# A change to a kernel

A Trainium2 kernel in Tile. Each change is traced through the code before it is run; then its result is given, and at the end why.

## The kernel

This version passes the check below. Lines that stand in the diff are not repeated here, as marked.

~~~python
from contextlib import ExitStack
import numpy as np
import concourse.bacc as bacc
import concourse.bass as bass
import concourse.tile as tile
from concourse import mybir
from concourse._compat import with_exitstack
from concourse.bass_utils import run_bass_kernel_spmd
# ... lines 9 to 14 stand in the diff
AF = mybir.ActivationFunctionType
ALU = mybir.AluOpType
AX = mybir.AxisListType
P = 128
C = 256
CK = C // P
BLK = 512
TT = BLK // P
D0 = 64
NH = 16
DK = 16
HG = 4
NG = NH // HG
# ... lines 28 to 33 stand in the diff
    tc: tile.TileContext,
    x_in: bass.AP,
    wqk0T: bass.AP,
    bqk0: bass.AP,
    wv0T: bass.AP,
    bv0: bass.AP,
    wo0T: bass.AP,
    bo0: bass.AP,
    wfT: bass.AP,
    bf: bass.AP,
    wqkv1T: bass.AP,
    wo1T: bass.AP,
    wrT: bass.AP,
    wkT: bass.AP,
    wvT: bass.AP,
    mu: bass.AP,
    cosd: bass.AP,
    sind: bass.AP,
    out: bass.AP,
):
    nc = tc.nc
    B, T, _ = x_in.shape
# ... lines 56 to 62 stand in the diff
    pav = ctx.enter_context(tc.tile_pool(name="pav", bufs=2, space=PSUM))
    ident = const.tile([P, P], F32, name="ident")
    make_identity(nc, ident)
    ident_b = const.tile([P, P], BF16, name="ident_b")
    make_identity(nc, ident_b)
    ident_h = const.tile([P, P], F16, name="ident_h")
# ... lines 69 to 80 stand in the diff
        return t
    def load_row(ap, name, cols):
        t = const.tile([P, cols], F32, name=name)
        nc.sync.dma_start(t, ap.partition_broadcast(P))
        return t
    def load_x(b, qb):
        t = work.tile([P, TT, C], F32, tag="x", name=f"x_{b}_{qb}", bufs=3)
        nc.sync.dma_start(
            t, x_in[b, qb * BLK : (qb + 1) * BLK, :].rearrange("(t p) c -> p t c", p=P)
        )
# ... lines 91 to 99 stand in the diff
    bf_bc = load_row(bf, "bf_bc", C)
    wo0 = const.tile([D0 + 1, C + 1], F32, name="wo0")
    nc.gpsimd.memset(wo0, 0.0)
    nc.gpsimd.memset(wo0[D0 : D0 + 1, C : C + 1], 1.0)
    nc.sync.dma_start(wo0[:D0, :C], wo0T)
    wqkv1 = load_w(wqkv1T, "wqkv1", 3 * C)
    wo1 = load_w(wo1T, "wo1", C)
    wr = load_w(wrT, "wr", C)
    wk = load_w(wkT, "wk", C)
    wv = load_w(wvT, "wv", C)
    mu_sb = const.tile([P, 2, CK], F32, name="mu_sb")
    nc.sync.dma_start(mu_sb, mu)
    omu_sb = const.tile([P, 2, CK], F32, name="omu_sb")
    nc.vector.tensor_scalar(omu_sb, mu_sb, -1.0, 1.0, ALU.mult, ALU.add)
    cos_sb = const.tile([P, T // P, DK // 2], F32, name="cos_sb")
    nc.sync.dma_start(cos_sb, cosd)
    sin_sb = const.tile([P, T // P, DK // 2], F32, name="sin_sb")
    nc.sync.dma_start(sin_sb, sind)
    nsin_sb = const.tile([P, T // P, DK // 2], F32, name="nsin_sb")
# ... lines 119 to 125 stand in the diff
    )
    nc.vector.tensor_scalar(wcf, wcf, 448.0, -448.0, ALU.min, ALU.max)
    nc.vector.tensor_scalar(
        wce.bitcast(I32), wcf.bitcast(I32), 0x7F800000, None, ALU.bitwise_and
    )
    nc.vector.tensor_scalar(wcm, wce, 2.0**-6, 1.5 * 2.0**20, ALU.max, ALU.mult)
    nc.vector.tensor_tensor(wcf, wcf, wcm, ALU.add)
# ... lines 133 to 169 stand in the diff
            for t in range(TT):
                nc.tensor.transpose(
                    pt[:, k, t * P : (t + 1) * P], src[:, t, k * P : (k + 1) * P], ident
# ... lines 173 to 273 stand in the diff
                nc.tensor.matmul(
                    av[: D0 + 1, c0:], v0[kt // TT][:, kt % TT, :], pT[:, j, c0:],
# ... lines 276 to 289 stand in the diff
                o = po[:, t - t0, :]
                nc.tensor.matmul(
                    o[:, : C + 1], cx[:, t * P : (t + 1) * P], wo0, start=True, stop=True
                )
                rs = small.tile([P, 1], F32, tag="rs0", name=f"rs_{tag}_{t}")
                nc.vector.reciprocal(rs, o[:, C : C + 1])
# ... lines 296 to 477 stand in the diff
        nc.vector.tensor_tensor(
# ... lines 479 to 502 stand in the diff
                nc.vector.scalar_tensor_tensor(
# ... lines 504 to 509 stand in the diff
            for k in range(CK):
                nc.tensor.matmul(
                    pk[:, d, :], wk[:, k, d * P : (d + 1) * P], xk[:, k, :],
                    start=(k == 0), stop=(k == CK - 1),
                )
# ... lines 515 to 525 stand in the diff
        nc.vector.tensor_tensor(sg, po.rearrange("p a n -> p (a n)"), sg, ALU.mult)
        xf = x.rearrange("p t c -> p (t c)")
        nc.gpsimd.tensor_tensor(xf, xf, sg, ALU.add)
# ... lines 529 to 546 stand in the diff
    )
    ang = np.outer(np.arange(T, dtype=np.float32), theta.astype(np.float32))
    lay = lambda a: np.ascontiguousarray(
        a.astype(np.float32).reshape(T // P, P, DK // 2).transpose(1, 0, 2)
    )
    return lay(np.cos(ang)), lay(np.sin(ang))
def kernel(**inputs):
    a = {n: np.asarray(v) for n, v in inputs.items()}
    x = a["L0_attn_y_all"]
    B, T, _ = x.shape
    cos, sin = _rope_tables(T)
    def T_(*names):
        return np.concatenate([a[n].T for n in names], axis=1)
# ... lines 560 to 567 stand in the diff
        "bo0": a["L0_attn_bo"],
        "wfT": T_("L0_ffn_weight"),
        "bf": a["L0_ffn_bias"],
        "wqkv1T": T_("L1_attn_W_Q", "L1_attn_W_K", "L1_attn_W_V"),
        "wo1T": T_("L1_attn_W_O"),
        "wrT": T_("L1_ffn_W_r"),
        "wkT": T_("L1_ffn_W_k"),
        "wvT": T_("L1_ffn_W_v"),
        "mu": np.stack([cols(a["L1_ffn_mu_r"]), cols(a["L1_ffn_mu_k"])], axis=1),
        "cosd": cos,
        "sind": sin,
    }
    nc = bacc.Bacc("TRN2", target_bir_lowering=False, num_devices=1)
    arrays, args = {}, []
    for name, v in given.items():
        v = np.ascontiguousarray(v)
        arrays[f"in_{name}"] = v
        args.append(
            nc.dram_tensor(
                f"in_{name}", v.shape, mybir.dt.from_np(v.dtype), kind="ExternalInput"
            ).ap()
        )
    args.append(nc.dram_tensor("out_y", (B, T, C), F32, kind="ExternalOutput").ap())
    with tile.TileContext(nc) as tc:
        seq_kernel(tc, *args)
    r = run_bass_kernel_spmd(nc, [arrays], core_ids=[0])
    return r.results[0]["out_y"]
~~~

## The check

Each version is built for the chip and then run in the instruction-level simulator with its race detector on. The run must end, and the outputs must be finite and agree with the reference within bounds. A version can fail by a data race, a semaphore race, a deadlock, NaN or inf, wrong values, a read of memory that it has not written, or a refusal by the build. The simulator fills memory that was never written with NaN and refuses most reads of bytes that still belong to an earlier tile. Tile gives a tile its slot at its first write; tiles of one tag take their slots in the order in which the code first writes them, while other ready work may be reordered; a deadlock over slots is found when the kernel is built. The race detector takes semaphore waits and drains, with what follows from them, as order. Queue order serves between TensorE's matmuls and transposes, except in the row-tile case below; on another engine it does not order a compute instruction's write after an earlier compute instruction's read, whatever the distance. It also counts as data races, when nothing orders them, two engines on one PSUM bank and 32-partition quadrant, reads included; two matmuls from different row tiles of one tiling mode into one bank and quadrant; and two Pool instructions in which different Q7 cores both read or both write the same 16 partitions, the cores being counted from each operand's start partition. A wait on an engine's compute instruction covers its earlier compute instructions. Most reads of SBUF or PSUM bytes last written under another tensor's name are refused, padding included.

## Change 1, to the kernel above

~~~diff
--- before.py
+++ after.py
@@ -9,6 +9,7 @@
 from concourse.masks import make_causal_mask, make_identity
 F32 = mybir.dt.float32
 F16 = mybir.dt.float16
+F32R = mybir.dt.float32r
 BF16 = mybir.dt.bfloat16
 FP8 = mybir.dt.float8e4
 I32 = mybir.dt.int32
@@ -28,6 +29,29 @@
 SLOT = 32
 LN_EPS = 1e-5
 NEG = -1e30
+W2, W4, PT = 8, 5, 4
+def weave(main, *sides):
+    gen, n = main
+    done = [0] * len(sides)
+    live = [True] * len(sides)
+    step = 0
+    for _ in gen:
+        step += 1
+        for i, (g, m, over) in enumerate(sides):
+            want = -(-m * step // max(over, 1))
+            while live[i] and done[i] < want:
+                try:
+                    next(g)
+                except StopIteration:
+                    live[i] = False
+                done[i] += 1
+    for i, (g, _, _) in enumerate(sides):
+        if live[i]:
+            for _ in g:
+                pass
+def chain(*gens):
+    for g in gens:
+        yield from g
 @with_exitstack
 def seq_kernel(
     ctx: ExitStack,
@@ -56,7 +80,7 @@
     NB = T // BLK
     PSUM = bass.MemoryType.PSUM
     const = ctx.enter_context(tc.tile_pool(name="const", bufs=1))
-    kv = ctx.enter_context(tc.tile_pool(name="kv", bufs=NB))
+    kv = ctx.enter_context(tc.tile_pool(name="kv", bufs=NB + 1))
     work = ctx.enter_context(tc.tile_pool(name="work", bufs=2))
     small = ctx.enter_context(tc.tile_pool(name="small", bufs=4))
     ps = ctx.enter_context(tc.tile_pool(name="ps", bufs=3, space=PSUM))
@@ -69,12 +93,8 @@
     make_identity(nc, ident_h)
     mask_b = const.tile([P, P], BF16, name="mask_b")
     make_causal_mask(nc, mask_b, mask_val=NEG)
-    maskT_b = const.tile([P, P], BF16, name="maskT_b")
-    nc.gpsimd.memset(maskT_b, 0.0)
-    nc.gpsimd.affine_select(
-        out=maskT_b, in_=maskT_b, pattern=[[1, P]], compare_op=ALU.is_ge,
-        fill=NEG, base=0, channel_multiplier=-1,
-    )
+    mhalf = const.tile([P, TT], F32, name="mhalf")
+    nc.gpsimd.memset(mhalf, -0.5)
     def load_w(ap, name, cols):
         t = const.tile([P, CK, cols], F32, name=name)
         nc.sync.dma_start(t, ap.rearrange("(k p) n -> p k n", p=P))
@@ -91,9 +111,9 @@
         return t
     order = [(b, qb) for b in range(B) for qb in range(NB)]
     xs = {order[0]: load_x(*order[0])}
-    wqk0 = load_w(wqk0T, "wqk0", 2 * D0)
+    wqk0 = load_w(wqk0T, "wqk0", 4 * D0)
     wv0 = load_w(wv0T, "wv0", D0)
-    bqk = const.tile([P, 1], F32, name="bqk")
+    bqk = const.tile([P, 2], F32, name="bqk")
     nc.sync.dma_start(bqk, bqk0)
     bv_bc = load_row(bv0, "bv_bc", D0)
     bo_bc = load_row(bo0, "bo_bc", C)
@@ -119,7 +139,7 @@
     nc.vector.tensor_scalar_mul(nsin_sb, sin_sb, -1.0)
     wf16 = const.tile([P, CK, C], F16, name="wf16")
     wcf, wce, wcm = (
-        work.tile([P, CK * C], F32, tag="w2", name=f"wc{i}", bufs=6) for i in range(3)
+        work.tile([P, CK * C], F32, tag="w2", name=f"wc{i}", bufs=W2) for i in range(3)
     )
     nc.sync.dma_start(
         wcf.rearrange("p (k n) -> p k n", k=CK), wfT.rearrange("(k p) n -> p k n", p=P)
@@ -133,37 +153,42 @@
     nc.vector.tensor_tensor(
         wf16.rearrange("p k n -> p (k n)"), wcf, wcm, ALU.subtract
     )
-    NPAD = 2
     pads = []
-    for i in range(NPAD):
-        t = const.tile([P, 2 * NH, SLOT], F32, name=f"pad{i}")
-        nc.gpsimd.memset(t, 0.0)
-        nc.gpsimd.memset(t[:, NH:, DK : DK + 1], 1.0)
+    for i in range(3):
+        t = const.tile([P, TT, HG, SLOT], F32R, name=f"pad{i}")
+        nc.gpsimd.memset(t.bitcast(F32), 0.0)
         pads.append(t)
+    ones = const.tile([P, P], F32R, name="ones")
+    nc.gpsimd.memset(ones.bitcast(F32), 0.0)
+    for h in range(HG):
+        nc.gpsimd.memset(ones[h * SLOT : h * SLOT + 2, :].bitcast(F32), 1.0)
     def sc_tile(name, dtype=F32):
         return ps.tile([P, 2, BLK], dtype, tag="sc", name=name)
+    def bank(name):
+        return pav.tile([P, BLK], F32, tag="av", name=name)
+    def half(name, dtype=F32):
+        return work.tile([P, BLK], dtype, tag="w2", name=name, bufs=W2)
     def layernorm(x, dst, tag):
         mv = small.tile([P, TT, 2], F32, tag="mv", name=f"mv_{tag}")
         for t in range(TT):
             st = small.tile([P, 6], F32, tag="st", name=f"st_{tag}_{t}")
             nc.vector.bn_stats(st, x[:, t, :])
             nc.vector.bn_aggr(mv[:, t, :], st)
+            if t == 1:
+                yield
         v = small.tile([P, TT], F32, tag="v", name=f"v_{tag}")
-        nc.vector.tensor_scalar_add(v, mv[:, :, 1], LN_EPS)
-        s = small.tile([P, TT], F32, tag="s", name=f"s_{tag}")
-        nc.scalar.activation(s, v, AF.Sqrt)
+        nc.gpsimd.tensor_scalar(v, mv[:, :, 1], LN_EPS, None, ALU.add)
         y = small.tile([P, TT], F32, tag="y", name=f"y_{tag}")
-        nc.vector.reciprocal(y, s)
-        a = small.tile([P, TT], F32, tag="a", name=f"a_{tag}")
-        nc.vector.tensor_tensor(a, v, y, ALU.mult)
-        nc.vector.tensor_tensor(a, a, y, ALU.mult)
-        nc.vector.tensor_scalar(a, a, -0.5, 1.5, ALU.mult, ALU.add)
-        nc.vector.tensor_tensor(y, y, a, ALU.mult)
+        nc.gpsimd.tensor_tensor(y, v, mhalf, ALU.pow)
+        yield
         for t in range(TT):
             nc.vector.tensor_scalar(
                 dst[:, t, :], x[:, t, :], mv[:, t, 0:1], y[:, t : t + 1],
                 ALU.subtract, ALU.mult, saturate=False,
             )
+            if t == 1:
+                yield
+        yield
     def transposed(src, dst, tag):
         pt = sc_tile(f"pt_{tag}")
         for k in range(CK):
@@ -173,101 +198,119 @@
                 )
         nc.vector.tensor_copy(dst[:, 0, :], pt[:, 0, :])
         nc.scalar.copy(dst[:, 1, :], pt[:, 1, :])
+        yield
     def w4(name, dtype=F32):
-        return work.tile([P, CK * BLK], dtype, tag="w4", name=name, bufs=6)
+        return work.tile([P, CK * BLK], dtype, tag="w4", name=name, bufs=W4)
     def w4n(name):
         return w4(name).rearrange("p (t c) -> p t c", t=TT)
     def w4t(name):
         return w4(name).rearrange("p (k n) -> p k n", k=CK)
-    def norm_t(x, tag):
-        xn = w4n(f"xn_{tag}")
-        layernorm(x, xn, tag)
-        xT = w4t(f"xT_{tag}")
-        transposed(xn, xT, tag)
-        return xT
     def token_mm(dst, lhsT, w, t):
         for k in range(CK):
             nc.tensor.matmul(
                 dst, lhsT[:, k, t * P : (t + 1) * P], w[:, k, :],
                 start=(k == 0), stop=(k == CK - 1),
             )
+    def shift_rows(nm, pad, heads, name):
+        hi, lo = pad[:, :, :heads, 0], pad[:, :, :heads, 1]
+        nc.vector.tensor_copy(hi, nm)
+        nc.vector.tensor_tensor(lo, nm, hi.bitcast(F32), ALU.subtract)
+        pt = bank(f"pt_{name}")
+        for t in range(TT):
+            nc.tensor.transpose(
+                pt[:, t * P : (t + 1) * P],
+                pad[:, t, :, :].rearrange("p h s -> p (h s)").bitcast(F32), ident,
+            )
+        sh = work.tile([P, BLK], F32R, tag="sh", name=name, bufs=3)
+        nc.scalar.copy(sh, pt)
+        return sh
+    def cut_future(p, c0, n):
+        nc.gpsimd.affine_select(
+            out=p[:, :n, c0 : c0 + P], in_=p[:, :n, c0 : c0 + P],
+            pattern=[[0, n], [1, P]], compare_op=ALU.is_ge, fill=0.0, base=0,
+            channel_multiplier=-1,
+        )
     kT0, v0 = {}, {}
     def l0_attention(b, qb, x):
         tag = f"a0_{b}_{qb}"
-        xT = norm_t(x, tag)
+        xn = w4n(f"xn_{tag}")
+        yield from layernorm(x, xn, tag)
+        for t in range(TT):
+            nc.gpsimd.tensor_tensor(x[:, t, :], x[:, t, :], bo_bc, ALU.add)
+        xT = w4t(f"xT_{tag}")
+        yield from transposed(xn, xT, tag)
         pq = sc_tile(f"pq_{tag}")
-        for k in range(CK):
-            nc.tensor.matmul(
-                pq[:, 0, :], wqk0[:, k, :], xT[:, k, :], start=(k == 0), stop=(k == CK - 1)
-            )
-        for t in range(TT):
-            token_mm(pq[:, 1, t * D0 : (t + 1) * D0], xT, wv0, t)
-        qT = work.tile([P, BLK], F32, tag="qT0", name=f"qT_{tag}", bufs=1)
-        kT = kv.tile([P, BLK], F32, tag="kT0", name=f"kT_{tag}")
-        nc.gpsimd.memset(qT[D0:, :], 0.0)
-        nc.gpsimd.memset(kT[D0:, :], 0.0)
-        nc.vector.tensor_scalar_add(qT[:D0, :], pq[:D0, 0, :], bqk[:D0, :])
-        nc.vector.tensor_scalar_add(kT[:D0, :], pq[D0:, 0, :], bqk[D0:, :])
-        nc.gpsimd.memset(kT[D0 : D0 + 1, :], 1.0)
-        va = kv.tile([P, TT, D0 + 1], F32, tag="v0", name=f"v_{tag}")
+        for i in range(2):
+            for k in range(CK):
+                nc.tensor.matmul(
+                    pq[:, i, :], wqk0[:, k, i * P : (i + 1) * P], xT[:, k, :],
+                    start=(k == 0), stop=(k == CK - 1),
+                )
+        qh = half(f"qh_{tag}", F32R)
+        nc.scalar.activation(qh, pq[:, 0, :], AF.Identity, bias=bqk[:, 0:1])
+        ql = half(f"ql_{tag}", F32R)
+        nc.vector.scalar_tensor_tensor(
+            ql, pq[:, 0, :], bqk[:, 0:1], qh.bitcast(F32), ALU.add, ALU.subtract
+        )
+        kT = kv.tile([P, BLK], F32R, tag="kT0", name=f"kT_{tag}", bufs=NB)
+        nc.scalar.activation(kT, pq[:, 1, :], AF.Identity, bias=bqk[:, 1:2])
+        nc.vector.scalar_tensor_tensor(
+            kT[D0:, :], pq[D0:, 1, :], bqk[D0:, 1:2], kT[D0:, :].bitcast(F32),
+            ALU.add, ALU.subtract,
+        )
+        yield
+        pv = bank(f"pv_{tag}")
+        for t in range(TT):
+            token_mm(pv[:, t * D0 : (t + 1) * D0], xT, wv0, t)
+        va = kv.tile([P, TT, D0 + 1], F32, tag="v0", name=f"v_{tag}", bufs=NB)
         nc.vector.tensor_tensor(
             va[:, :, :D0],
-            pq[:, 1, : TT * D0].rearrange("p (t d) -> p t d", t=TT),
+            pv[:, : TT * D0].rearrange("p (t d) -> p t d", t=TT),
             bv_bc[:, None, :].to_broadcast([P, TT, D0]),
             ALU.add,
         )
         nc.gpsimd.memset(va[:, :, D0 : D0 + 1], 1.0)
         kT0[qb], v0[qb] = kT, va
+        yield
         mx = small.tile([P, TT, NB], F32, tag="mx0", name=f"mx_{tag}")
         for t in range(TT):
             for kb0 in range(0, qb + 1, 2):
                 sc = sc_tile(f"m_{tag}_{t}_{kb0}")
                 for kb in range(kb0, min(kb0 + 2, qb + 1)):
                     w = BLK if kb < qb else (t + 1) * P
-                    nc.tensor.matmul(
-                        sc[:, kb - kb0, :w], qT[:, t * P : (t + 1) * P], kT0[kb][:, :w],
-                        start=True, stop=(kb < qb),
-                    )
+                    for q in (qh, ql):
+                        nc.tensor.matmul(
+                            sc[:, kb - kb0, :w], q[:, t * P : (t + 1) * P], kT0[kb][:, :w],
+                            start=(q is qh), stop=(kb < qb and q is ql),
+                        )
                     if kb == qb:
                         nc.tensor.matmul(
                             sc[:, kb - kb0, w - P : w], ident_b, mask_b,
                             start=False, stop=True,
                         )
                     nc.vector.reduce_max(mx[:, t, kb : kb + 1], sc[:, kb - kb0, :w], axis=AX.X)
+                yield
         nm = small.tile([P, TT], F32, tag="nm0", name=f"nm_{tag}")
         nc.vector.tensor_reduce(nm, mx[:, :, : qb + 1], AX.X, ALU.max, negate=True)
-        pm = pav.tile([P, BLK], F32, tag="av", name=f"pm_{tag}")
-        for t in range(TT):
-            nc.tensor.matmul(
-                pm[D0 : D0 + 1, t * P : (t + 1) * P], nm[:, t : t + 1], ident,
-                start=True, stop=True,
-            )
-        nc.vector.tensor_copy(qT[D0 : D0 + 1, :], pm[D0 : D0 + 1, :])
-        av = pav.tile([P, BLK], F32, tag="av", name=f"av_{tag}")
+        sh = shift_rows(nm[:, :, None], pads[2], 1, f"sh_{tag}")
+        yield
+        av = bank(f"av_{tag}")
         nkt = (qb + 1) * TT
-        steps = []
-        for kt in range(0, nkt, 2):
-            steps.append((kt, kt + 1))
         def weights(kts):
             sc = sc_tile(f"s_{tag}_{kts[0]}")
-            pT = work.tile([P, 2, BLK], F32, tag="pT", name=f"p_{tag}_{kts[0]}", bufs=4)
+            pT = work.tile([P, 2, BLK], F32, tag="pT", name=f"p_{tag}_{kts[0]}", bufs=PT)
             c0s = [max(kt - qb * TT, 0) * P for kt in kts]
             for j, (kt, c0) in enumerate(zip(kts, c0s)):
-                nc.tensor.matmul(
-                    sc[:, j, c0:],
-                    kT0[kt // TT][:, (kt % TT) * P : (kt % TT + 1) * P],
-                    qT[:, c0:],
-                    start=True, stop=(kt < qb * TT),
-                )
-                if kt >= qb * TT:
-                    nc.tensor.matmul(
-                        sc[:, j, c0 : c0 + P], ident_b, maskT_b, start=False, stop=True
-                    )
-            if c0s[-1] == 0:
+                keys = kT0[kt // TT][:, (kt % TT) * P : (kt % TT + 1) * P]
+                nc.tensor.matmul(sc[:, j, c0:], keys, qh[:, c0:], start=True, stop=False)
+                nc.tensor.matmul(sc[:, j, c0:], keys, ql[:, c0:], start=False, stop=False)
+                nc.tensor.matmul(sc[:, j, c0:], ones, sh[:, c0:], start=False, stop=True)
+            if kts[0] < qb * TT:
                 nc.scalar.activation(pT, sc, AF.Exp, scale=D0**-0.5)
             else:
                 for j, c0 in enumerate(c0s):
                     nc.scalar.activation(pT[:, j, c0:], sc[:, j, c0:], AF.Exp, scale=D0**-0.5)
+                    cut_future(pT[:, j : j + 1, :], c0, 1)
             return pT, c0s
         def weighted(kts, pT, c0s):
             for j, (kt, c0) in enumerate(zip(kts, c0s)):
@@ -276,14 +319,17 @@
                     start=(kt == 0), stop=(kt == nkt - 1),
                 )
         last = None
-        for kts in steps:
+        for kt in range(0, nkt, 2):
+            kts = (kt, kt + 1)
             now = (kts, *weights(kts))
             if last is not None:
                 weighted(*last)
             last = now
+            yield
         weighted(*last)
-        cx = work.tile([D0 + 1, BLK], F32, tag="w2", name=f"cx_{tag}", bufs=6)
+        cx = half(f"cx_{tag}")[: D0 + 1, :]
         nc.scalar.copy(cx, av[: D0 + 1, :])
+        yield
         for t0 in range(0, TT, 2):
             po = sc_tile(f"po_{tag}_{t0}")
             for t in (t0, t0 + 1):
@@ -296,182 +342,215 @@
                 nc.vector.scalar_tensor_tensor(
                     x[:, t, :], o[:, :C], rs, x[:, t, :], ALU.mult, ALU.add
                 )
-                nc.gpsimd.tensor_tensor(x[:, t, :], x[:, t, :], bo_bc, ALU.add)
+            yield
     def l0_ffn(b, qb, x):
         tag = f"f0_{b}_{qb}"
         q8 = work.tile([P, TT, C], FP8, tag="q8", name=f"q8_{tag}", bufs=1)
-        layernorm(x, q8, tag)
-        qh = work.tile([P, TT, C], F16, tag="qh", name=f"qh_{tag}", bufs=1)
+        yield from layernorm(x, q8, tag)
+        qh = work.tile([P, TT, C], F16, tag="w2", name=f"qh_{tag}", bufs=W2)
         nc.gpsimd.tensor_copy(qh, q8)
+        for t in range(TT):
+            nc.gpsimd.tensor_tensor(x[:, t, :], x[:, t, :], bf_bc, ALU.add)
+        yield
         pt = sc_tile(f"pt_{tag}", F16)
         for k in range(CK):
             for t in range(TT):
                 nc.tensor.transpose(
                     pt[:, k, t * P : (t + 1) * P], qh[:, t, k * P : (k + 1) * P], ident_h
                 )
-        qhT = work.tile([P, CK, BLK], F16, tag="qhT", name=f"qhT_{tag}", bufs=1)
+        qhT = work.tile([P, CK, BLK], F16, tag="w2", name=f"qhT_{tag}", bufs=W2)
         nc.vector.tensor_copy(qhT, pt)
-        for t in range(TT):
-            nc.gpsimd.tensor_tensor(x[:, t, :], x[:, t, :], bf_bc, ALU.add)
+        yield
         po = sc_tile(f"po_{tag}")
         for t in range(TT):
             token_mm(po[:, t // 2, (t % 2) * C : (t % 2 + 1) * C], qhT, wf16, t)
-        oh = work.tile([P, TT * C], F16, tag="oh", name=f"oh_{tag}", bufs=1)
+        oh = work.tile([P, TT * C], F16, tag="w2", name=f"oh_{tag}", bufs=W2)
         nc.scalar.copy(oh, po.rearrange("p a n -> p (a n)"))
         nc.gpsimd.tensor_tensor(
             x.rearrange("p t c -> p (t c)"), x.rearrange("p t c -> p (t c)"), oh, ALU.add
         )
-    kT1, v1 = {}, {}
-    pad_i = [0]
-    def l1_scores(b, qb, x):
+        yield
+    kT1, v1, q1 = {}, {}, {}
+    VW = NH * (DK + 1) + SLOT - DK - 1
+    def l1_project(b, qb, x):
         tag = f"a1_{b}_{qb}"
-        xT = norm_t(x, tag)
-        kT = kv.tile([P, NG, BLK], F32, tag="kT1", name=f"kT_{tag}")
-        va = kv.tile([P, TT, NH, SLOT], F32, tag="v1", name=f"v_{tag}")
-        nc.gpsimd.memset(va[:, :, :, DK:], 1.0)
+        xn = w4n(f"xn_{tag}")
+        yield from layernorm(x, xn, tag)
+        xT = w4t(f"xT_{tag}")
+        yield from transposed(xn, xT, tag)
+        kT = kv.tile([P, NG, BLK], F32R, tag="kT1", name=f"kT_{tag}")
+        va = kv.tile([P, TT, VW], F32, tag="v1", name=f"v_{tag}")
+        nc.gpsimd.memset(va, 1.0)
         kT1[qb], v1[qb] = kT, va
-        qT = work.tile([P, NG, BLK], F32, tag="qT1", name=f"qT_{tag}", bufs=2)
+        qs = [
+            [
+                work.tile([P, 2, BLK], F32R, tag="qT1", name=f"q{n}_{tag}_{g}", bufs=6)
+                for n in "hl"
+            ]
+            for g in range(0, NG, 2)
+        ]
+        q1[b, qb] = qs
+        H2 = DK // 2
         for t in range(TT):
             it = qb * TT + t
             cols = slice(t * P, (t + 1) * P)
             pq = sc_tile(f"pq_{tag}_{t}")
             token_mm(pq[:, 0, :], xT, wqkv1[:, :, : 2 * C], t)
             token_mm(pq[:, 1, :C], xT, wqkv1[:, :, 2 * C :], t)
+            qk = half(f"qk_{tag}_{t}")
+            nc.scalar.copy(qk, pq[:, 0, :])
             nc.scalar.copy(
-                va[:, t, :, :DK], pq[:, 1, :C].rearrange("p (h d) -> p h d", h=NH)
+                va[:, t, : NH * (DK + 1)].rearrange("p (h d) -> p h d", h=NH)[:, :, :DK],
+                pq[:, 1, :C].rearrange("p (h d) -> p h d", h=NH),
             )
-            pad = pads[pad_i[0] % NPAD]
-            pad_i[0] += 1
-            H2 = DK // 2
-            qk = pq[:, 0, :].rearrange("p (h d) -> p h d", d=H2)
-            ra = work.tile([P, 4 * NH, H2], F32, tag="w2", name=f"ra_{tag}_{t}", bufs=6)
-            nc.vector.tensor_tensor(
-                ra, qk, cos_sb[:, it : it + 1, :].to_broadcast([P, 4 * NH, H2]), ALU.mult
+            yield
+            ra = half(f"ra_{tag}_{t}")
+            nc.gpsimd.tensor_tensor(
+                ra.rearrange("p (h d) -> p h d", d=H2), qk.rearrange("p (h d) -> p h d", d=H2),
+                cos_sb[:, it : it + 1, :].to_broadcast([P, 4 * NH, H2]), ALU.mult,
             )
-            qk2 = pq[:, 0, :].rearrange("p (h z d) -> p h z d", z=2, d=H2)
-            rb = work.tile([P, 2 * NH, 2, H2], F32, tag="w2", name=f"rb_{tag}_{t}", bufs=6)
+            qk2 = qk.rearrange("p (h z d) -> p h z d", z=2, d=H2)
+            rb = half(f"rb_{tag}_{t}")
+            rb2 = rb.rearrange("p (h z d) -> p h z d", z=2, d=H2)
             for z, s in ((0, nsin_sb), (1, sin_sb)):
-                nc.vector.tensor_tensor(
-                    rb[:, :, z, :], qk2[:, :, 1 - z, :],
+                nc.gpsimd.tensor_tensor(
+                    rb2[:, :, z, :], qk2[:, :, 1 - z, :],
                     s[:, it : it + 1, :].to_broadcast([P, 2 * NH, H2]), ALU.mult,
                 )
+            qd = half(f"qd_{tag}_{t}")
             nc.gpsimd.tensor_tensor(
-                pad[:, :, :DK],
-                ra.rearrange("p (h z) d -> p h (z d)", z=2),
-                rb.rearrange("p h z d -> p h (z d)"),
+                qd.rearrange("p (h z d) -> p h z d", z=2, d=DK),
+                *(
+                    r[:, :C].rearrange("p (h d) -> p h d", d=DK)[:, :, None, :]
+                    .to_broadcast([P, NH, 2, DK])
+                    for r in (ra, rb)
+                ),
                 ALU.add,
             )
-            nc.gpsimd.memset(pad[:, :NH, DK : DK + 1], 0.0)
-            def slots(first, name):
-                pt = pav.tile([P, BLK], F32, tag="av", name=name)
-                for g in range(NG):
-                    nc.tensor.transpose(
-                        pt[:, g * P : (g + 1) * P],
-                        pad[:, first + g * HG : first + (g + 1) * HG, :].rearrange(
-                            "p h s -> p (h s)"
-                        ),
-                        ident,
-                    )
-                return pt.rearrange("p (g n) -> p g n", g=NG)
-            nc.scalar.copy(kT[:, :, cols], slots(NH, f"kt_{tag}_{t}"))
-            q0 = work.tile([P, NG, P], F32, tag="w2", name=f"q0_{tag}_{t}", bufs=6)
-            nc.scalar.copy(q0, slots(0, f"qt_{tag}_{t}"))
-            mx = small.tile([P, NB, NH], F32, tag="mx1", name=f"mx_{tag}_{t}")
+            nc.gpsimd.tensor_tensor(ra[:, C:], ra[:, C:], rb[:, C:], ALU.add)
+            kn = half(f"kn_{tag}_{t}", F32R)
+            kn2 = kn.rearrange("p (h z d) -> p h z d", z=2, d=DK)
+            rk = ra[:, C:].rearrange("p (h d) -> p h d", d=DK)
+            nc.scalar.copy(kn2[:, :, 0, :], rk)
+            nc.vector.tensor_tensor(
+                kn2[:, :, 1, :], rk, kn2[:, :, 0, :].bitcast(F32), ALU.subtract
+            )
+            yield
+            pk = bank(f"pk_{tag}_{t}")
+            for g in range(NG):
+                nc.tensor.transpose(
+                    pk[:, g * P : (g + 1) * P], kn[:, g * P : (g + 1) * P].bitcast(F32), ident
+                )
+            nc.scalar.copy(kT[:, :, cols], pk.rearrange("p (g n) -> p g n", g=NG))
+            pt = bank(f"pt_{tag}_{t}")
+            for g in range(NG):
+                nc.tensor.transpose(
+                    pt[:, g * P : (g + 1) * P], qd[:, g * P : (g + 1) * P], ident
+                )
+            for g, (qh, ql) in enumerate(qs):
+                src = pt[:, 2 * g * P : 2 * (g + 1) * P].rearrange("p (g n) -> p g n", g=2)
+                nc.scalar.copy(qh[:, :, cols], src)
+                nc.vector.tensor_tensor(
+                    ql[:, :, cols], src, qh[:, :, cols].bitcast(F32), ALU.subtract
+                )
+            yield
+    shifts = {}
+    def l1_maxima(b, qb, g):
+        tag = f"m1_{b}_{qb}_{g}"
+        qh, ql = (q[:, g % 2, :] for q in q1[b, qb][g // 2])
+        mx = small.tile([P, TT, HG, NB], F32, tag="mx1", name=f"mx_{tag}")
+        for t in range(TT):
+            cols = slice(t * P, (t + 1) * P)
             for kb in range(qb + 1):
                 w = BLK if kb < qb else (t + 1) * P
-                for g in range(NG):
-                    scs = [sc_tile(f"m_{tag}_{t}_{kb}_{g}_{i}") for i in range(2)]
+                scs = [sc_tile(f"m_{tag}_{t}_{kb}_{i}") for i in range(2)]
+                for q in (qh, ql):
                     for h in range(HG):
                         r = slice(h * SLOT, (h + 1) * SLOT)
                         nc.tensor.matmul(
-                            scs[h // 2][:, h % 2, :w], q0[r, g, :], kT1[kb][r, g, :w],
-                            start=True, stop=(kb < qb),
+                            scs[h // 2][:, h % 2, :w], q[r, cols], kT1[kb][r, g, :w],
+                            start=(q is qh), stop=(kb < qb and q is ql),
                         )
-                    if kb == qb:
-                        for h in range(HG):
-                            nc.tensor.matmul(
-                                scs[h // 2][:, h % 2, w - P : w], ident_b, mask_b,
-                                start=False, stop=True,
-                            )
-                    for i in range(2):
-                        h0 = g * HG + 2 * i
-                        nc.vector.reduce_max(
-                            mx[:, kb, h0 : h0 + 2], scs[i][:, :, :w], axis=AX.X
+                if kb == qb:
+                    for h in range(HG):
+                        nc.tensor.matmul(
+                            scs[h // 2][:, h % 2, w - P : w], ident_b, mask_b,
+                            start=False, stop=True,
                         )
-            nc.vector.tensor_reduce(
-                pad[:, :NH, DK], mx[:, : qb + 1, :].rearrange("p k h -> p h k"),
-                AX.X, ALU.max, negate=True,
-            )
-            nc.scalar.copy(qT[:, :, cols], slots(0, f"qs_{tag}_{t}"))
-        return qT
-    def l1_context(b, qb, x, qT):
-        tag = f"c1_{b}_{qb}"
+                for i in range(2):
+                    nc.vector.reduce_max(
+                        mx[:, t, 2 * i : 2 * i + 2, kb], scs[i][:, :, :w], axis=AX.X
+                    )
+                yield
+        nm = small.tile([P, TT, HG], F32, tag="nm1", name=f"nm_{tag}")
+        nc.vector.tensor_reduce(nm, mx[:, :, :, : qb + 1], AX.X, ALU.max, negate=True)
+        shifts[b, qb, g] = shift_rows(nm, pads[g % 2], HG, f"sh_{tag}")
+        yield
+    def l1_context(b, qb, g, cn):
+        tag = f"c1_{b}_{qb}_{g}"
+        qh, ql = (q[:, g % 2, :] for q in q1[b, qb][g // 2])
+        sh = shifts.pop((b, qb, g))
         nkt = (qb + 1) * TT
-        cn = w4n(f"cn_{tag}")
-        for g in range(NG):
-            av = pav.tile([P, BLK], F32, tag="av", name=f"av_{tag}_{g}")
-            def weights(kt):
-                c0 = max(kt - qb * TT, 0) * P
-                kcols = slice((kt % TT) * P, (kt % TT + 1) * P)
-                scs = [sc_tile(f"s_{tag}_{g}_{kt}_{i}") for i in range(2)]
+        av = bank(f"av_{tag}")
+        def weights(kt):
+            c0 = max(kt - qb * TT, 0) * P
+            kcols = slice((kt % TT) * P, (kt % TT + 1) * P)
+            scs = [sc_tile(f"s_{tag}_{kt}_{i}") for i in range(2)]
+            for i in range(3):
                 for h in range(HG):
                     r = slice(h * SLOT, (h + 1) * SLOT)
                     nc.tensor.matmul(
-                        scs[h // 2][:, h % 2, c0:], kT1[kt // TT][r, g, kcols],
-                        qT[r, g, c0:], start=True, stop=(kt < qb * TT),
+                        scs[h // 2][:, h % 2, c0:],
+                        ones[r, :] if i == 2 else kT1[kt // TT][r, g, kcols],
+                        sh[r, c0:] if i == 2 else (qh, ql)[i][r, c0:],
+                        start=(i == 0), stop=(i == 2),
                     )
+            pTs = []
+            for i in range(2):
+                pT = work.tile(
+                    [P, 2, BLK], F32, tag="pT", name=f"p_{tag}_{kt}_{i}", bufs=PT
+                )
+                nc.scalar.activation(pT[:, :, c0:], scs[i][:, :, c0:], AF.Exp, scale=DK**-0.5)
                 if kt >= qb * TT:
-                    for h in range(HG):
-                        nc.tensor.matmul(
-                            scs[h // 2][:, h % 2, c0 : c0 + P], ident_b, maskT_b,
-                            start=False, stop=True,
-                        )
-                pTs = []
-                for i in range(2):
-                    pT = work.tile(
-                        [P, 2, BLK], F32, tag="pT", name=f"p_{tag}_{g}_{kt}_{i}", bufs=4
-                    )
-                    nc.scalar.activation(
-                        pT[:, :, c0:], scs[i][:, :, c0:], AF.Exp, scale=DK**-0.5
-                    )
-                    pTs.append(pT)
-                return pTs, c0
-            def weighted(kt, pTs, c0):
-                for h in range(HG):
-                    nc.tensor.matmul(
-                        av[h * SLOT : (h + 1) * SLOT, c0:],
-                        v1[kt // TT][:, kt % TT, g * HG + h, :],
-                        pTs[h // 2][:, h % 2, c0:],
-                        start=(kt == 0), stop=(kt == nkt - 1),
-                    )
-            last = None
-            for kt in range(nkt):
-                now = (kt, *weights(kt))
-                if last is not None:
-                    weighted(*last)
-                last = now
-            weighted(*last)
-            cs = work.tile([P, BLK], F32, tag="w2", name=f"cs_{tag}_{g}", bufs=6)
-            nc.vector.tensor_copy(cs, av)
-            pt = pav.tile([P, BLK], F32, tag="av", name=f"pt_{tag}_{g}")
-            for t in range(TT):
-                nc.tensor.transpose(
-                    pt[:, t * P : (t + 1) * P], cs[:, t * P : (t + 1) * P], ident
-                )
-            nat = pt.rearrange("p (t h s) -> p t h s", t=TT, h=HG)
-            rs = small.tile([P, TT, HG], F32, tag="rs1", name=f"rs_{tag}_{g}")
-            nc.vector.reciprocal(rs, nat[:, :, :, DK])
-            for t in range(TT):
-                nc.vector.tensor_tensor(
-                    cn[:, t, g * HG * DK : (g + 1) * HG * DK].rearrange(
-                        "p (h d) -> p h d", h=HG
-                    ),
-                    nat[:, t, :, :DK],
-                    rs[:, t, :, None].to_broadcast([P, HG, DK]),
-                    ALU.mult,
-                )
+                    cut_future(pT, c0, 2)
+                pTs.append(pT)
+            return pTs, c0
+        def weighted(kt, pTs, c0):
+            for h in range(HG):
+                at = (g * HG + h) * (DK + 1)
+                nc.tensor.matmul(
+                    av[h * SLOT : (h + 1) * SLOT, c0:],
+                    v1[kt // TT][:, kt % TT, at : at + SLOT],
+                    pTs[h // 2][:, h % 2, c0:],
+                    start=(kt == 0), stop=(kt == nkt - 1),
+                )
+        last = None
+        for kt in range(nkt):
+            now = (kt, *weights(kt))
+            if last is not None:
+                weighted(*last)
+            last = now
+            yield
+        weighted(*last)
+        cs = half(f"cs_{tag}")
+        nc.scalar.copy(cs, av)
+        pt = bank(f"pt_{tag}")
+        for t in range(TT):
+            nc.tensor.transpose(pt[:, t * P : (t + 1) * P], cs[:, t * P : (t + 1) * P], ident)
+        nat = pt.rearrange("p (t h s) -> p t h s", t=TT, h=HG)
+        rs = small.tile([P, TT, HG], F32, tag="rs1", name=f"rs_{tag}")
+        nc.vector.reciprocal(rs, nat[:, :, :, DK])
+        nc.vector.tensor_tensor(
+            cn[:, :, g * HG * DK : (g + 1) * HG * DK].rearrange("p t (h d) -> p t h d", h=HG),
+            nat[:, :, :, :DK],
+            rs[:, :, :, None].to_broadcast([P, TT, HG, DK]),
+            ALU.mult,
+        )
+        yield
+    def l1_output(b, qb, x, cn):
+        tag = f"o1_{b}_{qb}"
         cT = w4t(f"cT_{tag}")
-        transposed(cn, cT, tag)
+        yield from transposed(cn, cT, tag)
         po = sc_tile(f"po_{tag}")
         for t in range(TT):
             token_mm(po[:, t // 2, (t % 2) * C : (t % 2 + 1) * C], cT, wo1, t)
@@ -479,24 +558,26 @@
             x.rearrange("p t c -> p (t c)"), po.rearrange("p a n -> p (a n)"),
             x.rearrange("p t c -> p (t c)"), ALU.add,
         )
+        yield
     before = {}
     def l1_ffn(b, qb, x):
         tag = f"f1_{b}_{qb}"
         xn = w4n(f"xn_{tag}")
-        layernorm(x, xn, tag)
-        xs_ = work.tile([P, CK, BLK + 1], F32, tag="xs", name=f"xs_{tag}")
+        yield from layernorm(x, xn, tag)
+        xs_ = work.tile([P, CK, BLK + 1], F32, tag="xs", name=f"xs_{tag}", bufs=1)
         if qb == 0:
             nc.gpsimd.memset(xs_[:, :, 0:1], 0.0)
         else:
-            nc.gpsimd.tensor_copy(xs_[:, :, 0:1], before[0][:, :, BLK : BLK + 1])
-        before[0] = xs_
+            nc.gpsimd.tensor_copy(xs_[:, :, 0:1], before[0])
         cur = xs_[:, :, 1:]
-        transposed(xn, cur, tag)
+        yield from transposed(xn, cur, tag)
+        before[0] = small.tile([P, CK, 1], F32, tag="before", name=f"before_{tag}", bufs=2)
+        nc.gpsimd.tensor_copy(before[0], xs_[:, :, BLK : BLK + 1])
         mixed = []
         for i in range(2):
             m = w4t(f"mix_{tag}_{i}")
             for k in range(CK):
-                tm = work.tile([P, BLK], F32, tag="w2", name=f"tm_{tag}_{i}_{k}", bufs=6)
+                tm = half(f"tm_{tag}_{i}_{k}")
                 nc.scalar.activation(
                     tm, xs_[:, k, :BLK], AF.Copy, scale=omu_sb[:, i, k : k + 1]
                 )
@@ -504,6 +585,7 @@
                     m[:, k, :], cur[:, k, :], mu_sb[:, i, k : k + 1], tm, ALU.mult, ALU.add
                 )
             mixed.append(m)
+            yield
         xr, xk = mixed
         pk = sc_tile(f"pk_{tag}")
         for d in range(CK):
@@ -515,11 +597,13 @@
         ka = w4t(f"ka_{tag}")
         nc.scalar.activation(ka, pk, AF.Relu)
         nc.gpsimd.tensor_tensor(ka, ka, ka, ALU.mult)
+        yield
         pr = sc_tile(f"pr_{tag}")
         for t in range(TT):
             token_mm(pr[:, t // 2, (t % 2) * C : (t % 2 + 1) * C], xr, wr, t)
         sg = w4n(f"sg_{tag}").rearrange("p t c -> p (t c)")
         nc.scalar.activation(sg, pr.rearrange("p a n -> p (a n)"), AF.Sigmoid)
+        yield
         po = sc_tile(f"po_{tag}")
         for t in range(TT):
             token_mm(po[:, t // 2, (t % 2) * C : (t % 2 + 1) * C], ka, wv, t)
@@ -529,18 +613,56 @@
         nc.sync.dma_start(
             out[b, qb * BLK : (qb + 1) * BLK, :].rearrange("(t p) c -> p t c", p=P), x
         )
-    def first(i):
-        x = xs[order[i]]
-        l0_attention(*order[i], x)
-        l0_ffn(*order[i], x)
-        return l1_scores(*order[i], x)
+        yield
+    def before_scores(i):
+        b, qb = order[i]
+        if i > 0:
+            xs[b, qb] = load_x(b, qb)
+        x = xs[b, qb]
+        return chain(l0_attention(b, qb, x), l0_ffn(b, qb, x), l1_project(b, qb, x)), (
+            30 + TT * (qb // 2 + 1) + 2 * (qb + 1)
+        )
+    def n_maxima(i):
+        return TT * (order[i][1] + 1) + 1
+    def n_context(i):
+        return TT * (order[i][1] + 1) + 1
+    N = len(order)
+    for _ in before_scores(0)[0]:
+        pass
+    for _ in l1_maxima(*order[0], 0):
+        pass
+    ending = None
     for i, (b, qb) in enumerate(order):
-        if i + 1 < len(order):
-            xs[order[i + 1]] = load_x(*order[i + 1])
         x = xs[b, qb]
-        qT = first(i)
-        l1_context(b, qb, x, qT)
-        l1_ffn(b, qb, x)
+        cn = w4n(f"cn_{b}_{qb}")
+        total = NG * n_context(i)
+        if i + 1 < N:
+            coming, n_coming = before_scores(i + 1)
+        for g in range(NG):
+            sides = []
+            if g + 1 < NG:
+                sides.append((l1_maxima(b, qb, g + 1), n_maxima(i), n_context(i)))
+                if i + 1 < N:
+                    sides.append((take(coming, n_coming // 3 + 1), n_coming // 3 + 1, n_context(i)))
+                if ending is not None:
+                    sides.append((take(ending, 6), 6, n_context(i)))
+            elif i + 1 < N:
+                for _ in coming:
+                    pass
+                sides.append((l1_maxima(*order[i + 1], 0), n_maxima(i + 1), n_context(i)))
+            weave((l1_context(b, qb, g, cn), n_context(i)), *sides)
+        if ending is not None:
+            for _ in ending:
+                pass
+        ending = chain(l1_output(b, qb, x, cn), l1_ffn(b, qb, x))
+    for _ in ending:
+        pass
+def take(gen, n):
+    for _ in range(n):
+        try:
+            yield next(gen)
+        except StopIteration:
+            return
 def _rope_tables(T):
     theta = np.float32(1.0) / np.float32(10000.0) ** (
         np.arange(0, DK, 2, dtype=np.float32) / np.float32(DK)
@@ -560,8 +682,10 @@
     cols = lambda v: v.reshape(CK, P).T
     given = {
         "x": x,
-        "wqk0T": T_("L0_attn_Wq", "L0_attn_Wk"),
-        "bqk0": np.concatenate([a["L0_attn_bq"], a["L0_attn_bk"]])[:, None],
+        "wqk0T": T_("L0_attn_Wq", "L0_attn_Wq", "L0_attn_Wk", "L0_attn_Wk"),
+        "bqk0": np.stack(
+            [np.concatenate([a[n], a[n]]) for n in ("L0_attn_bq", "L0_attn_bk")], axis=1
+        ),
         "wv0T": T_("L0_attn_Wv"),
         "bv0": a["L0_attn_bv"],
         "wo0T": T_("L0_attn_Wo"),
~~~

### Trace

1. Diff hunks, in order.
- `F32R`, constants `W2, W4, PT = 8, 5, 4`, helpers `weave`, `chain`.
- `kv` pool grows to `NB + 1`. `maskT_b` goes, `mhalf` comes.
- `wqk0` becomes [128, 2, 256], `bqk` [128, 2]. Tag w2 takes `W2` slots.
- `pads` become three [P, 4, 4, 32] F32R tiles. `ones` is new.
- `layernorm` becomes a generator and uses Pool `pow`.
- `shift_rows` (tags av and sh), `cut_future` (Pool on pT).
- `l0_attention`: hi/lo split q and k, and `kT0`/`v0` with `bufs=NB`.
- `l0_ffn`: its f16 tiles move to w2.
- `l1_scores` splits into `l1_project` (kT1, v1, qT1 with 6 slots) and `l1_maxima`. `l1_context` runs per group. `l1_output` is new.
- `l1_ffn`: xs has one slot, and the `before` column is copied out.
- The driver interleaves block i's contexts with block i+1's projection and block i-1's ending.
- Host side: q and k weights are duplicated.

2. Constants. The `ones` rows 32h and 32h+1 are 1.0, the rest 0. A pad transposes to rows 32h (hi) and 32h+1 (lo). So `ones` times `sh` adds hi + lo, minus the maximum. For layer 0, `pads[2]` fills only head 0, and the other rows are zero from the memset. The sum is right.

3. Layer 0 hi/lo. `pq[:, 0]` holds q twice and `pq[:, 1]` holds k twice. `kT[D0:]` becomes k+b minus rounded k. The products with `qh` and `ql` give all four terms. The `scalar_tensor_tensor` on rows 64 to 127 has one PSUM tensor and one SBUF tensor, and every operand starts at partition 64. It is legal.

4. Layernorm. `mv`, `v`, `mhalf` and `y` are SBUF tiles, so Pool touches no PSUM there. All [P, 4] elements of `mhalf` are written. `cut_future` works on pT in SBUF and fills 0 where query is less than key, which replaces the removed mask matmuls.

5. Value slices. `at` is at most 15*17 = 255, and 255 + 32 = 287. `VW` = 272 + 32 - 17 = 287. They fit, and the memset covers padding. Rows 17 to 31 of a slot receive the next head's columns, which `nat[:, :, :, :DK]` and column DK never use.

6. Row tiles. In `l1_context`, head h uses rows `r` for keys and for `ones[r, :]`, always into bank `scs[h // 2][:, h % 2]`. Each bank therefore sees one row tile, and TensorE queue order serves.

7. Does tag av (2 banks) deadlock? A context holds one bank from kt=0 to the `cs` copy. Layer 0's `av` holds the other. `l1_maxima` takes `n_maxima` = 4(qb+1)+1 steps against the same `n_context`, so its `shift_rows` bank comes in the last step, after `scalar.copy(cs, av)`. Two banks are enough.

8. Does pT with 4 slots deadlock? While `weights(kt)` writes two, two of kt-1 and one of layer 0 may be live, five in all. The release comes from `weighted(*last)`, which reads only old pT and does not need the new one. It is ready work, so no cycle forms.

9. Tag qT1, 6 slots. A block takes 4. Layer 0 of block i+1 yields 11+X times (X = 4(qb//2+1) + 2(qb+1)), its ffn 7, and the project layernorm and transpose 5. The first q write is near step 26+X. Two takes give about 22+2X/3 steps, so it falls in g=2, when pair 0 of block i is dead. 2 + 4 = 6 fits.

10. Tags w2 and w4. Project holds up to five w2 tiles, plus one `cs` and one or two `tm`, at most 8. For w4: `cn`, `xT`, and two of the ending are live, within 5. Tag sh: layer 0's, context g's and g+1's make three.

11. Which keys does a context see when the next block is projected early? `l1_project` runs `kT1[qb], v1[qb] = kT, va`. The key is `qb` without `b`, while `q1[b, qb]` and `shifts[b, qb, g]` carry `b`. Readers look up late: `kT1[kb][r, g, :w]` in maxima, `kT1[kt // TT]` and `v1[kt // TT]` in context. Within one batch, block i+1 writes key qb+1, which block i never reads. That case closes.

12. At a batch boundary: order[i] = (0, NB-1), order[i+1] = (1, 0). X = 6 and n_coming = 36, so each take gives 13 steps. Layer 0 has 17 yields, the ffn 7, the project layernorm 4 and its transpose 1, total 29. Step 30 assigns `kT1[0]`. g=0 and g=1 give 26, so this is step 4 of g=2's take.

13. With NB = 4 as an example, `n_context` is 17 and the take's fourth step falls at main step 4. `l1_maxima(0, 3, 3)` next runs its step 5: t=1, kb=0, w=512, reading `kT1[0][r, 3, :512]`. That is now batch 1's new kT. Its first columns are written two project steps later, by `nc.scalar.copy(kT[:, :, cols], ...)`, and columns 384 to 511 only at t=3. Nothing sets kT beforehand, while `va` has its memset. The matmul reads a tile never written. The `NB + 1` buffers keep the old tile's bytes but not its name in the dictionary.

14. Later, context g=3 of (0, NB-1) uses batch 1's keys and values for its block 0, since `coming` was drained. That would be wrong values, but it comes after the unwritten read. The old order ran each block's context before the next projection, so it never met this.

15. B comes from `x_in.shape` and its value is not printed. With B = 1 the boundary never occurs. The loop over b and `NB + 1`, needed only across batches, point to B > 1. The Trainium skill does not say how the builder treats F32R operands filled through an F32 bitcast.

16. Weighing: space cannot be totalled. The slot counts close. The certain fault for B > 1 is the overwritten `kT1[0]`, met first as a read of an unwritten key tile in the maxima of the last block of a batch, ahead of the wrong values in g=3. The forecast is a read of never-written memory. The remaining chance of passing is B = 1.

Verdict before the run: it reads memory that it has not written, or goes out of bounds (chance of passing: 27 in 100).

### Result

The version produced NaN or inf.

~~~text
NonfiniteError: dt.float32@s_c1_0_0_0_0_0_606_set:[[1024, 128], [1, 1024]]_acted has 1 nonfinite elements, 0.000762939453125%
~~~

## Trying a fix

The message names `s_c1_0_0_0_0_0`: layer 1, block (0, 0), g=0, kt=0, i=0. One nonfinite result among 128*1024 activations is its 0.00076%. `nm` is the maximum over keys up to the query, but the new `weights` no longer adds `maskT_b`, so a future key's score may exceed it without bound. At scale 0.25, an excess above about 355 makes `AF.Exp` infinite before `cut_future` writes 0. The repair must bound future scores before Exp; a minimum over each diagonal block keeps the Pool cut. Layer 0's diagonal has the same slip. The separate fault of steps 11 to 14, `kT1` and `v1` keyed without `b`, is mended too, since it would follow if B exceeds 1.

~~~diff
--- before.py
+++ after.py
@@ -310,4 +310,7 @@
             else:
                 for j, c0 in enumerate(c0s):
+                    nc.vector.tensor_scalar(
+                        sc[:, j, c0 : c0 + P], sc[:, j, c0 : c0 + P], 64.0, None, ALU.min
+                    )
                     nc.scalar.activation(pT[:, j, c0:], sc[:, j, c0:], AF.Exp, scale=D0**-0.5)
                     cut_future(pT[:, j : j + 1, :], c0, 1)
@@ -382,5 +385,5 @@
         va = kv.tile([P, TT, VW], F32, tag="v1", name=f"v_{tag}")
         nc.gpsimd.memset(va, 1.0)
-        kT1[qb], v1[qb] = kT, va
+        kT1[b, qb], v1[b, qb] = kT, va
         qs = [
             [
@@ -469,5 +472,5 @@
                         r = slice(h * SLOT, (h + 1) * SLOT)
                         nc.tensor.matmul(
-                            scs[h // 2][:, h % 2, :w], q[r, cols], kT1[kb][r, g, :w],
+                            scs[h // 2][:, h % 2, :w], q[r, cols], kT1[b, kb][r, g, :w],
                             start=(q is qh), stop=(kb < qb and q is ql),
                         )
@@ -502,5 +505,5 @@
                     nc.tensor.matmul(
                         scs[h // 2][:, h % 2, c0:],
-                        ones[r, :] if i == 2 else kT1[kt // TT][r, g, kcols],
+                        ones[r, :] if i == 2 else kT1[b, kt // TT][r, g, kcols],
                         sh[r, c0:] if i == 2 else (qh, ql)[i][r, c0:],
                         start=(i == 0), stop=(i == 2),
@@ -511,4 +514,9 @@
                     [P, 2, BLK], F32, tag="pT", name=f"p_{tag}_{kt}_{i}", bufs=PT
                 )
+                if kt >= qb * TT:
+                    nc.vector.tensor_scalar(
+                        scs[i][:, :, c0 : c0 + P], scs[i][:, :, c0 : c0 + P],
+                        64.0, None, ALU.min,
+                    )
                 nc.scalar.activation(pT[:, :, c0:], scs[i][:, :, c0:], AF.Exp, scale=DK**-0.5)
                 if kt >= qb * TT:
@@ -521,5 +529,5 @@
                 nc.tensor.matmul(
                     av[h * SLOT : (h + 1) * SLOT, c0:],
-                    v1[kt // TT][:, kt % TT, at : at + SLOT],
+                    v1[b, kt // TT][:, kt % TT, at : at + SLOT],
                     pTs[h // 2][:, h % 2, c0:],
                     start=(kt == 0), stop=(kt == nkt - 1),
~~~

Future scores enter Exp at no more than 64, so the exponent is at most 16 in layer 1 and 8 in layer 0, and `cut_future` still zeroes them. Allowed scores lie near or below 0 and stay as they are. No tile is added, and `NB + 1` slots hold the batch-keyed tiles. The remaining risks are a changed order leading to a slot deadlock, and wrong values hidden behind the overflow, such as from F32R rounding. Chance of passing: 77 in 100.

The patched version passed the check.

The patched version passed, so bounding the diagonal scores cures the overflow and keeps the Pool cut; it was not run on a chip. Since `cut_future` writes 0 over the future elements either way, the clamp changes only the intermediate that the check refused, and no value that `weighted` reads. It gives up the direct step from matmul to Exp on diagonal blocks, where a VectorE instruction now stands between. No run tested the layer 0 clamp or the `b` keys alone, and the failing run had not reached the key fault. The code shows no further place to mend.

## Why change 1 failed

The deciding rule is that a causal maximum does not bound future scores, so where their excess can overflow the exponential and the check refuses a nonfinite intermediate, they must be masked or bounded before it. It follows from the code; that a nonfinite intermediate is refused comes from the message. Before the change, the `maskT_b` matmuls with NEG = -1e30 protected both layers.

On a chip, likely only the checker objects: `affine_select` with `fill=0.0` covers exactly the cut elements before `weighted` reads them. Nothing was run there.

The trace in hindsight. The forecast before the first run was not right: it named a read of unwritten memory, while the run reported a nonfinite value from another cause.

Step 4 decided it: `cut_future` "replaces the removed mask matmuls" is false. They acted before Exp; it acts after.

Step 7, "against the same `n_context`", is false for the last group, which pairs `n_maxima(i + 1)` with `n_context(i)`: with the trace's example of NB = 4, 5 against 17 from qb = 3 to 0, so the last maxima step falls at main step 14. Two banks still serve, since `coming` is drained.

Step 16, "The remaining chance of passing is B = 1", is false: this failure is in block (0, 0), which runs for every B. Its "met first" also misses a reader: with NB = 4, `weighted` for kt = 3 of group 2 runs in main step 5, just before that maxima step, and already takes batch 1's `v1[0]`.

The key fault of steps 11 to 14 depends on B > 1, not printed, and was not reached. The patched version removes it with `kT1[b, kt // TT]` and `v1[b, kt // TT]`.

To carry over. When a causal mask moves from before an exponential to after it, check whether the subtracted maximum also covers the masked scores; if it does not, the masked elements can overflow before they are cut.
